# A change to a kernel

A Trainium2 kernel in raw Bass. Each change is traced through the code before it is run; then its result is given, and at the end why.

## The inputs

The reference program's inputs, by name, type and shape:

~~~text
L0_attn_x: float32 [8, 512, 128]
L0_attn_Wq: float32 [128, 128]
L0_attn_Wk: float32 [128, 128]
L0_attn_Wv: float32 [128, 128]
L0_attn_Wo: float32 [128, 128]
L0_attn_bo: float32 [128]
L0_ffn_Wr: float32 [128, 32]
L0_ffn_br: float32 [32]
L0_ffn_Wg_s: float32 [128, 64]
L0_ffn_bg_s: float32 [64]
L0_ffn_Wu_s: float32 [128, 64]
L0_ffn_bu_s: float32 [64]
L0_ffn_Wd_s: float32 [64, 128]
L0_ffn_bd_s: float32 [128]
L0_ffn_Wg: float32 [32, 128, 64]
L0_ffn_bg: float32 [32, 64]
L0_ffn_Wu: float32 [32, 128, 64]
L0_ffn_bu: float32 [32, 64]
L0_ffn_Wd: float32 [32, 64, 128]
L0_ffn_bd: float32 [32, 128]
L1_attn_w_qkv: float32 [128, 384]
L1_attn_w_out: float32 [128, 128]
L1_attn_b_out: float32 [128]
L1_attn_gamma: float32 [128]
L1_attn_beta: float32 [128]
L1_ffn_W1: float32 [8, 128, 512]
L1_ffn_b1: float32 [8, 512]
L1_ffn_W2: float32 [8, 512, 128]
L1_ffn_b2: float32 [8, 128]
L1_ffn_Wr: float32 [128, 8]
L1_ffn_br: float32 [8]
~~~

## The kernel

This version passes the check below. Parts that the changes do not touch are left out, as marked.

~~~python
from contextlib import ExitStack
import itertools
import numpy as np
import concourse.bass as bass
from concourse import mybir
ALU = mybir.AluOpType
ACT = mybir.ActivationFunctionType
AX_X = mybir.AxisListType.X
F32 = mybir.dt.float32
F32R = mybir.dt.float32r
BF16 = mybir.dt.bfloat16
U32 = mybir.dt.uint32
P = 128
D = 128
NB, S = 8, 512
NT = S // P
H, HD = 16, 8
# ... lines 18 to 22 left out
NJ = E1 * HC
# ... lines 24 to 40 left out
STAGES = ("ffn0", "attn0", "ffn0", "ffn1", "attn1", "ffn1")
# ... lines 42 to 47 left out
NW1_LOADS = 4
LOAD1 = NW1 * P // (NW1_LOADS * NB)
# ... lines 50 to 55 stand in the diff
DOWNS = ("down0", "down1", "down2")
TAIL = {
    ("ffn0", "ffn0"): ((0, "pe", "down0"), (1, "pe", "down1"), (2, "pe", "down2"), (3, "act", "y_out"), (4, "pe", "y_tok"), (5, "dve", "x_up")),
    ("attn0", "ffn0"): ((0, "pe", "down0"), (0, "pe", "down1"), (0, "pe", "down2"), (0, "act", "y_out"), (1, "pe", "y_tok"), (1, "dve", "x_up")),
    ("ffn1", "ffn0"): ((0, "pe", "down0"), (1, "pe", "down1"), (2, "pe", "down2"), (3, "act", "y_out"), (5, "pe", "y_tok"), (6, "dve", "x_up")),
    ("ffn1", "ffn1"): ((0, "pe", "down0"), (1, "pe", "down1"), (2, "pe", "down2"), (3, "dve", "combine"), (5, "pe", "y_tok"), (6, "dve", "x_up")),
    ("attn1", "ffn1"): ((0, "pe", "down0"), (0, "pe", "down1"), (0, "pe", "down2"), (0, "dve", "combine"), (0, "pe", "y_tok"), (0, "dve", "x_up")),
    ("attn0", "attn0"): ((1, "pe", "pv_2"), (4, "dve", "half"), (6, "dve", "fin"),
# ... lines 64 to 71 stand in the diff
QKV_STEPS = (("pool", "keep"), ("pe", "q"), ("act", "q_hi"), ("dve", "q_lo"), ("pe", "k"), ("act", "k_hi"), ("dve", "k_lo"), ("pe", "v"), ("act", "v_out"))
NORM_STEPS = (("dve", "ln_a"), ("dve", "ln_b"), ("pool", "rstd"), ("dve", "xn_a"), ("dve", "xn_b"), ("pe", "turn"), ("act", "hi"), ("dve", "lo"))
ROUTE_STEPS = (("pe", "logits"), ("act", "lgT"), ("pe", "lg"), ("act", "aff"), ("dve", "top_a"), ("dve", "top_b"), ("dve", "top_c"),
               ("act", "exp"), ("dve", "top_d"), ("pe", "wT"), ("act", "wT_out"))
PREP = {
    "ffn0": ((0, 0, 1, 2, 3, 4, 4, 5), (6, 6, 7, 7, 8, 9, 10, 10, 11, 12, 12)),
# ... lines 78 to 90 stand in the diff
W1_BEFORE = (4, 9, 12, 15)
HEADS_AT = (5, 7)
PC = 32
NROW = 3
PRING = 3
NS1 = NQ * NT
NF = 5
# ... lines 98 to 106 stand in the diff
LOAD = 1024
MAX_AT = (4, 9, 14, 19)
# ... lines 109 to 117 left out
        self.sem, self.per = sem, per
# ... lines 119 to 126 left out
SLOTS = {"ffn0": NPS, "attn0": NS0, "ffn1": NJ, "attn1": NS1}
BIAS_AT = 10
class AttnMemory:
    def __init__(self, which, alloc, part):
        def sb(name, shape, dt, stack=part):
            return alloc(name, shape, dt, stack)
        self.q_st = sb(which + "_q_st", [P, NQ, S], F32R)
# ... lines 134 to 140 stand in the diff
        self.attn = sb(which + "_attn", [P, NBLK, PC], F32)
        with ExitStack() as shared:
            stack = shared if which == "attn0" else part
            self.o_turn = sb(which + "_o_turn", [P, NBLK, PC], F32, stack)
            self.aT = sb(which + "_aT", [P, S], F32, stack)
# ... lines 146 to 155 stand in the diff
    with ctx:
        def sb(name, shape, dt, stack=ctx):
            return stack.enter_context(nc.sbuf_tensor(name, shape, dt))
        def sem(name):
            return ctx.enter_context(nc.semaphore(name))
        x = sb("x", [P, NB * NT, D], F32)
# ... lines 162 to 167 left out
        xn = sb("xn", [P, NT, D], F32)
# ... lines 169 to 174 left out
        y_ve, y_rstd = sb("y_ve", [P, NT], F32), sb("y_rstd", [P, NT], F32)
# ... lines 176 to 185 left out
        with ExitStack() as part:
            mem1 = AttnMemory("attn1", sb, part)
        w0_hi, w0_lo = sb("w0_hi", [P, NW0, P], F32R), sb("w0_lo", [P, NW0, P], F32R)
        aT_mix = mixed_sb
        with ExitStack() as part:
            mem0 = AttnMemory("attn0", sb, part)
        w1_hi, w1_lo = sb("w1_hi", [P, NW1, P], F32R), sb("w1_lo", [P, NW1, P], F32R)
        with ExitStack() as part:
            stage_w = sb("stage_w", [P, 4, LOAD], F32, part)
            stage_c = sb("stage_c", [P, C_SEL0], F32, part)
            stage_bd = sb("stage_bd", [96, D], F32, part)
        with ExitStack() as part:
# ... lines 198 to 207 stand in the diff
            mx = sb("mx", [P, NT, P], F32R, part)
        with ExitStack() as part:
            probs = sb("probs", [P, PRING, QUAD, S], F32, part)
        pair = [ctx.enter_context(nc.psum_tensor(f"pair{i}", [P, 2, S], F32)) for i in range(NPAIR)]
        bank6, bank7 = (ctx.enter_context(nc.psum_tensor(f"bank{i}", [P, S], F32)) for i in (6, 7))
        bank = [pair[i // 2][:, i % 2, :] for i in range(2 * NPAIR)] + [bank6, bank7]
# ... lines 214 to 222 left out
        lgT_ps, lgT_ready, lg_ps, aff_ready, wT_ps, wT_ready = map(sem, (
# ... lines 224 to 230 left out
        silu_ready, prod_ready, hid_ready = sem("silu_ready"), sem("prod_ready"), sem("hid_ready")
        hi_ready, lo_ready, h_used = sem("hi_ready"), sem("lo_ready"), sem("h_used")
        yT_ready, y_tok = sem("yT_ready"), sem("y_tok")
        x_done = sem("x_done")
        u1_ready, hid1_ready, hi1a_ready, hi1v_ready, lo1p_ready, lo1v_ready, h1_used = map(sem, (
            "u1_ready", "hid1_ready", "hi1a_ready", "hi1v_ready", "lo1p_ready", "lo1v_ready", "h1_used"))
        b2_ps, b2_folded = sem("b2_ps"), sem("b2_folded")
        ze_ready, acc_ready = map(sem, ("ze_ready", "acc_ready"))
        proj_ps, hi_cut, lo_cut, v_ready = map(sem, ("proj_ps", "hi_cut", "lo_cut", "v_ready"))
        v_put, zeroed = sem("v_put"), sem("zeroed")
        scr_w, st_in = sem("scratch_written"), [sem(f"stack_in{g}") for g in range(NQ)]
        init0, init1 = Steps(sem("init0_steps"), 3), Steps(sem("init1_steps"), 3)
        s_ready, k_zeroed, mx_zeroed = sem("s_ready"), sem("k_zeroed"), sem("mx_zeroed")
# ... lines 244 to 250 stand in the diff
        y_scaled, kept, x_biased, y_var, y_rstd_ready = map(sem, ("y_scaled", "kept", "x_biased", "y_var", "y_rstd_ready"))
        perm_out, mix_in = sem("perm_out"), sem("mix_in")
        out_sem = sem("out_sem")
        loads = []
        for src, hi, lo, n in ((w0, w0_hi, w0_lo, NW0 * P), (wa, wa_hi, wa_lo, 8 * P)):
# ... lines 256 to 266 left out
        class Chunk:
# ... lines 268 to 280 left out
            def G(self):
# ... lines 282 to 286 left out
            def gf(self):
                return self.stages_before("ffn") * NB + (self.c if self.kind[:3] == "ffn" else 0)
            @property
            def ga(self):
                return self.stages_before("attn") * NB + self.c
            @property
            def parity(self):
                return self.c % 2
            @property
            def half(self):
                return 0 if self.kind[:4] == "attn" else self.parity
            def before(self):
                if self.first:
                    return Chunk(self.s - 1, NB - 1) if self.s else None
                return Chunk(self.s, self.c - 1)
            def after(self):
# ... lines 303 to 309 left out
        def products(eng, o, w_hi_, w_lo_, v_hi, v_lo, start=True, stop=True, **kw):
            eng.matmul(o, w_hi_, v_hi, start=start, stop=False, **kw)
            eng.matmul(o, w_hi_, v_lo, start=False, stop=False, **kw)
            return eng.matmul(o, w_lo_, v_hi, start=False, stop=stop, **kw)
# ... lines 314 to 319 left out
        def prep_table(body_kind, kind, behind=""):
# ... lines 321 to 327 left out
        def run(eng, who, prep, tail_, main, between=None):
            def body(s, c):
                ch = Chunk(s, c)
                before, after = ch.before(), ch.after()
# ... lines 332 to 342 left out
            for s in range(len(STAGES)):
# ... lines 344 to 346 left out
                with eng.Fori(1, NB - 1) as c:
                    body(s, c)
                body(s, NB - 1)
            ch = Chunk(len(STAGES) - 1, NB - 1)
            for _, engine, step in TAIL[ch.kind, ch.kind]:
                if engine == who:
# ... lines 353 to 360 stand in the diff
            uses = NP // NWB * 2 * ch.stages_before("ffn0") * NB + E1 // NWB * ch.stages_before("ffn1") * NB
            mine, each = (NP // NWB, 2) if ch.kind == "ffn0" else (E1 // NWB, 1)
            return wb_in[i % NWB], 16 * (uses + each * (mine * ch.c + i // NWB + 1))
# ... lines 364 to 370 stand in the diff
                return p0_full, ch.g * NS0 + n + 1
            if what == "max":
                return q_full, NQ * ch.g + max_quad(n) + 1
            return s_used, ch.g * NS0 + n + AHEAD + 1
        def in_chunk(ch, use):
            return use[0] == "k" or not ch.last or use[1] < (NS0 - AHEAD if use[0] == "q" else MAX_AT[-1])
        def last_reader(ch, use):
# ... lines 378 to 385 left out
            return filled(ch.before(), USES[b])
        def pe_prep(eng, step, ch):
            w_hi_, w_lo_, blk, ne = (w0_hi, w0_lo, WR0, E0) if ch.kind == "ffn0" else (w1_hi, w1_lo, WR1, E1)
            if step == "turn":
                eng.wait_ge(ln_steps.sem, ch.G * 13 + 13)
                after_attn = ch.first and ch.s and STAGES[ch.s - 1][:4] == "attn"
                if ch.kind[:4] == "attn" and not ch.first or after_attn:
# ... lines 393 to 399 stand in the diff
                    if not ch.first and ch.before().first and ch.s and STAGES[ch.s - 1][:4] == "attn":
                        eng.wait_ge(x_done, ONE + ch.G - 1)
                for t in range(NT):
                    ins = eng.transpose(bank7[:, t * P:(t + 1) * P], xn[:, t, :], ident[:, :])
                ins.then_inc(xnT_ps, 1)
            if step == "logits":
                eng.wait_ge(xnT_lo_ready, ch.G + 1)
                if ch.s == FIRST1 and ch.first:
                    eng.wait_ge(w1_lo_done, ONE + 1)
                products(eng, bank7[:, :], w_hi_[:, blk, :], w_lo_[:, blk, :],
                         xnT_hi[:, ch.half, :], xnT_lo[:, ch.half, :]).then_inc(lgT_ps, 1)
            if step == "lg":
                eng.wait_ge(lgT_ready, ch.gf + 1)
                settle(eng)
                for t in range(NT):
                    ins = eng.transpose(bank7[:, t * ne:(t + 1) * ne], lgT[0:ne, t * P:(t + 1) * P], ident[0:ne, 0:ne])
                ins.then_inc(lg_ps, 1)
# ... lines 417 to 422 stand in the diff
            if step == "q":
                eng.wait_ge(xnT_lo_ready, ch.G + 1)
            if step in ("k", "v"):
                eng.wait_ge(lo_cut, 2 * ch.ga + "qkv".index(step))
            if step in ("q", "k"):
                i = "qk".index(step)
                products(eng, bank7[:, :], wa_hi[:, ch.layer, i, :], wa_lo[:, ch.layer, i, :],
                         xnT_hi[:, ch.half, :], xnT_lo[:, ch.half, :]).then_inc(proj_ps, 1)
            if step == "v":
                for t in range(NT):
                    ts = slice(t * P, (t + 1) * P)
                    ins = products(eng, bank7[:, ts], xnT_hi[:, ch.half, ts], xnT_lo[:, ch.half, ts],
                                   wa_hi[:, ch.layer, 2, :], wa_lo[:, ch.layer, 2, :])
                ins.then_inc(proj_ps, 1)
        def down0(eng, ch, p):
# ... lines 438 to 441 left out
            ins = products(eng, bank[5][:, :], w0_hi[:, DOWN0 + p, :], w0_lo[:, DOWN0 + p, :],
# ... lines 443 to 457 left out
        def pv0(eng, ch, quad, part):
            if part == 0:
                eng.wait_ge(v_put, NQ * ch.ga + quad + 1)
            if part == 0 and quad % 2 == 0 and not ch.first:
                eng.wait_ge(o_turned, 2 * ch.ga + quad // 2)
            elif part == 0 and quad == 2:
                eng.wait_ge(o_turned, 2 * ch.ga + 1)
            eng.wait_ge(p0_masked, ch.g * NS0 + quad * NF + (2, 4, 5)[part])
            for kb in ((0,), (1, 3), (2,))[part]:
                q0 = kb * P
                for j in range(QUAD):
                    fill = (j // 2, 2 + j // 2, 4)[part]
                    at = (0, P if kb == 1 else 0, 256 * (j // 2))[part]
                    ins = eng.matmul(bank6[PC * j:PC * (j + 1), q0:S], mem0.v_st[:, kb, quad, j, :],
# ... lines 472 to 486 stand in the diff
            mem = ch.mem
            if step in DOWNS:
                if ch.kind == "ffn0":
                    down0(eng, ch, NPS - LAG + DOWNS.index(step))
                else:
                    down1(eng, ch, NJ - LAG + DOWNS.index(step))
            if step == "y_tok":
                if ch.kind == "ffn0":
                    eng.wait_ge(yT_ready, ch.g + 1)
                else:
                    eng.wait_ge(acc_ready, ROUND + ch.g * E1 + E1)
                eng.wait_ge(x_done, ONE + ch.G)
                if ch.s == FIRST1 - 1 and ch.last or ch.s == FIRST1 and ch.first:
                    eng.wait_ge(b2_folded, 1)
                for t in range(NT):
# ... lines 502 to 514 stand in the diff
                else:
# ... lines 516 to 522 stand in the diff
            base = ROUND + ch.g * NPS
            eng.wait_ge(hid_ready, base + reader(p, NGATE, NPS))
            xh, xl = xnT_hi[:, ch.half, :], xnT_lo[:, ch.half, :]
            products(eng, gate_bank(p)[:, :], w0_hi[:, GATE0 + p, :], w0_lo[:, GATE0 + p, :], xh, xl).then_inc(g_ready, 1)
            eng.wait_ge(prod_ready, base + reader(p, 2, NPS))
            products(eng, bank[2 + p % 2][:, :], w0_hi[:, UP0 + p, :], w0_lo[:, UP0 + p, :], xh, xl).then_inc(u_ready, 1)
            if p >= LAG:
                down0(eng, ch, p - LAG)
        def pe_ffn1(eng, ch, j):
            if j == 0 and ch.s == FIRST1 and ch.first:
                eng.wait_ge(w1_lo_done, ONE + NW1_LOADS * NB)
                eng.wait_ge(x_done, ONE + ch.G - 1)
                for e in range(E1):
                    shifted = range(e * HC + 1, (e + 1) * HC, 2)
                    for i, (k, w) in enumerate(itertools.product(shifted, (w1_hi, w1_lo))):
                        ins = eng.matmul(bank6[:, e:e + 1], w[:, DOWN1 + k, :].bitcast(F32), bias[:, B1 + k:B1 + k + 1],
# ... lines 539 to 549 left out
        def heads_in(fill):
            which = Q_FILLS[fill][0]
            return range(QUAD) if which is None else (2 * which, 2 * which + 1)
        def scores_by_query(eng, ch, f, b):
# ... lines 554 to 562 left out
            for half in range(2):
# ... lines 564 to 569 left out
                ins = eng.matmul(o, identb, neg if fill < 2 else neg.unsqueeze(1).broadcast_to([P, 2, P]),
                                 start=False, stop=True, skip_group_check=True)
            ins.then_inc(s_ready, 1)
        def scores_by_key(eng, ch, f, b):
# ... lines 574 to 576 left out
            for j in heads_in(fill):
                at0 = 256 * (j // 2) if fill == NF - 1 else 0
                for i, (kb, at) in enumerate(K_FILLS[fill][1]):
                    w, at = S - kb * P, at + at0
                    ins = eng.matmul(pair[b][:, j % 2, at:at + w], mem0.k_one[:, quad, j, kb * P:(kb + 1) * P],
                                     mem0.q_st[:, quad, kb * P:S], start=(i == 0 and at0 == 0), stop=True, skip_group_check=True)
            ins.then_inc(st_ready, 1)
        def maxima_to_rows(eng, ch, quad, b):
            eng.wait_ge(neg_max.sem, 2 * (NQ * ch.g + quad + 1))
            eng.matmul(pair[b][:, 0, :], ident_r[:, :], mem0.q_st[:, quad, :], start=True, stop=False, skip_group_check=True)
            for t in range(NT):
                ins = eng.matmul(pair[b][:, 0, t * P:(t + 1) * P], mx[:, t, :], ident_r[:, :], start=False, stop=True, skip_group_check=True)
            ins.then_inc(q_ps, 1)
        def pe_attn0(eng, ch, n):
# ... lines 591 to 615 left out
            if n == NF - 1 and ch.first:
                eng.wait_ge(x_done, ONE + ch.s * NB)
# ... lines 618 to 622 left out
        def pe_attn1(eng, ch, n):
            quad, kb, i = n // NT, n % NT, ch.g * NS1 + n
            if kb == 0:
# ... lines 626 to 638 stand in the diff
                eng.wait_ge(xnT_ps, ONE + ch.G + 1)
                eng.activation(xnT_hi[:, ch.half, :], bank7[:, :], ACT.Copy).then_inc(xnT_hi_ready, 1)
            if step == "lgT":
                eng.wait_ge(lgT_ps, ch.gf + 1)
                eng.wait_ge(w_out, 16 * ch.gf)
                eng.activation(lgT[0:ne, :], bank7[0:ne, :], ACT.Identity, bias=bias[0:ne, br:br + 1]).then_inc(lgT_ready, 1)
            if step == "aff":
                eng.wait_ge(lg_ps, ch.gf + 1)
                src = bank7[:, 0:NT * ne].rearrange("p (t e) -> p t e", e=ne)
                eng.activation(aff[:, :, 0:ne], src, ACT.Sigmoid if ch.kind == "ffn0" else ACT.Copy).then_inc(aff_ready, 1)
# ... lines 649 to 662 left out
        def act_tail(eng, step, ch):
            mem = ch.mem
# ... lines 665 to 695 left out
        def act_ffn1(eng, ch, j):
# ... lines 697 to 699 left out
            if j % 2 == 0:
                i, half = j // 2, NJ // 2
# ... lines 702 to 712 left out
        def act_attn0(eng, ch, n):
            quad, fill = n // NF, n % NF
            if n == 0 and ch.first:
                rows_to_stack(eng, ch, 0, ring(("max", MAX_AT[-1] - NS0)))
                eng.wait_ge(x_done, ONE + ch.s * NB)
            if n in MAX_AT and in_chunk(ch, ("max", n)):
                rows_to_stack(eng, ch if max_quad(n) < NQ else ch.after(), max_quad(n) % NQ, ring(("max", n)))
            if quad or not ch.first:
                eng.wait_ge(pv0_done, 3 * (NQ * ch.g + quad - 1) + 1 + fill // 2)
            eng.wait_ge(st_ready, ch.g * NS0 + n + 1)
            eng.activation(probs0[:, fill, :, :], pair[ring(("k", n))][:, :, :], ACT.Exp).then_inc(p0_full, 1)
        def act_attn1(eng, ch, n):
            i = ch.g * NS1 + n
# ... lines 726 to 735 stand in the diff
                st.begin(ch.G)
                if ch.s:
                    eng.wait_ge(x_done, ONE + ch.G - NB + 1)
# ... lines 739 to 748 left out
            if step in ("xn_a", "xn_b"):
# ... lines 750 to 752 left out
                before = ch.before()
# ... lines 754 to 883 left out
        def dve_ffn1(eng, ch, j):
            if j % 2 == 1:
# ... lines 886 to 893 left out
                eng.scalar_tensor_tensor(h_lo[:, j % NH1, :], bank[j % 3][:, :], floor, h_hi[:, j % NH1, :].bitcast(F32),
                                         ALU.max, ALU.subtract).then_inc(lo1v_ready, 1)
# ... lines 896 to 898 left out
        def take_half(eng, ch, half):
            mem, n = ch.mem, 2 * ch.ga + half
            if ch.causal:
                eng.wait_ge(pv0_done, 3 * (NQ * ch.g + 2 * half + 2))
# ... lines 903 to 909 stand in the diff
            eng.transpose(mem.o_turn[:, :, :].rearrange("p n c -> p (n c)"), src[:, :]).then_inc(o_turned, 1)
            eng.wait_ge(o_turned, n + 1)
            o = mem.o_turn[:, :, 0:2 * VC].rearrange("p n (g c) -> p n g c", c=VC)
            if ch.causal:
                eng.reciprocal(rden[:, 1, :, :], o[:, :, :, HD]).then_inc(rden_ready, 1)
            else:
                eng.tensor_scalar(rden[:, 0, :, :], o[:, :, :, HD], KERN_EPS, None, ALU.add).then_inc(eps_added, 1)
                eng.wait_ge(eps_added, 2 * ch.g + half + 1)
# ... lines 918 to 924 left out
        def finish(eng, ch):
            mem = ch.mem
# ... lines 927 to 934 left out
        def maximum(eng, ch, f, b):
# ... lines 936 to 938 left out
            src = pair[b]
# ... lines 940 to 961 left out
        def dve_attn0(eng, ch, n):
# ... lines 963 to 970 left out
            elif not ch.last:
                maximum(eng, ch.after(), f - NS0, ring(("q", n)))
            if n == HALF_AT["attn0"]:
                take_half(eng, ch, 0)
        def dve_attn1(eng, ch, n):
            i = ch.g * NS1 + n
# ... lines 977 to 986 stand in the diff
            if step == "x_up":
                eng.wait_ge(y_tok, ch.gf + 1)
                settle(eng)
                eng.scalar_tensor_tensor(xs_of(ch), bank6[:, :].rearrange("p (t d) -> p t d", d=D), 0.5, xs_of(ch),
                                         ALU.mult, ALU.add).then_inc(x_done, 1)
            if step == "half":
                take_half(eng, ch, 1)
            if step == "fin":
                finish(eng, ch)
            if step == "aT_lo":
# ... lines 997 to 1003 stand in the diff
                eng.tensor_tensor(xs_of(ch), ob, xs_of(ch), ALU.add).then_inc(x_done, 1)
            if step == "y_norm":
                st = tail
# ... lines 1007 to 1013 stand in the diff
                    v = st.mark(eng.bn_stats(y_stats[:, t, :], xk[:, t, :]))
                eng.wait_ge(st.sem, v)
                settle(eng)
                for t in range(NT):
                    v = st.mark(eng.bn_aggr(y_mv[:, t, :], y_stats[:, t, :]))
# ... lines 1019 to 1025 stand in the diff
                                                    ALU.subtract, ALU.mult))
                tail.end()
        def pool_prep(eng, step, ch):
            if step == "rstd":
                eng.wait_ge(ln_steps.sem, ch.G * 13 + 9)
                eng.tensor_tensor(rstd[:, :], ve[:, :], mhalf[:, :], ALU.pow).then_inc(rstd_ready, 1)
            if step == "keep":
# ... lines 1033 to 1039 stand in the diff
        def pool_tail(eng, step, ch):
            if step == "y_rstd":
                eng.wait_ge(y_var, ch.g + 1)
# ... lines 1043 to 1049 stand in the diff
                eng.tensor_tensor(xs_of(ch), xs_of(ch), xk, ALU.add).then_inc(x_done, 1)
        def put_values(eng, ch, quad):
            if ch is None or ch.kind[:4] != "attn":
                return
            if quad == 0:
                eng.wait_ge(v_ready, ch.ga + 1)
# ... lines 1056 to 1086 left out
        def pool_main(eng, ch, slot):
# ... lines 1088 to 1104 left out
                                      ALU.subtract).then_inc(lo1p_ready, 1)
            else:
# ... lines 1107 to 1113 stand in the diff
                    rows_ = [r for r in range(NROW) if (r == (1 if i == 0 else 2)) == (part == 1)]
                    for r in rows_:
                        eng.dma_start(stacks[i, :, r * HD:(r + 1) * HD, :],
                                      ch.mem.parts[:, i, part, :].bitcast(F32)).then_inc(scr_w, 16)
        def read_stacks(eng, ch, g):
            if g == 0:
# ... lines 1120 to 1136 stand in the diff
            heads = mixed[bass.ds(ch.ga, 1), :, :].rearrange("g (a j d) s -> g j a d s", j=QUAD, d=HD)[0]
            for j in range(QUAD):
                eng.dma_start(heads[j], ch.mem.aT[PC * j:PC * (j + 1), :]).then_inc(perm_out, 16)
        def heads_back(eng, ch):
            eng.wait_ge(perm_out, 64 * (ch.ga + 1))
            settle(eng)
            eng.wait_ge(aT_lo_ready, ch.ga)
            settle(eng)
            eng.dma_start(mixed_sb[:, :].rearrange("p (h r) -> p h r", h=H),
                          mixed[bass.ds(ch.ga, 1), :, :].rearrange("g (h d) (q r) -> g (d q) h r", d=HD, q=GQ)[0]).then_inc(mix_in, 16)
        def store_weights(eng, ch):
# ... lines 1148 to 1150 left out
            eng.dma_start(weights[bass.ds(ch.gf, 1), 0:ne, :].rearrange("g e s -> (g e) s"), lgT[0:ne, :]).then_inc(w_out, 16)
        def spread(eng, ch, i):
            if i == 0:
                eng.wait_ge(w_out, 16 * (ch.gf + 1))
            before = ch.before()
            if i >= NWB:
                if ch.kind == "ffn0":
                    eng.wait_ge(prod_ready, ROUND + ch.g * NPS + i - NWB + 1)
                else:
                    eng.wait_ge(ze_ready, ROUND + ch.g * E1 + i - NWB + 1)
            elif before is not None and before.kind == "ffn0":
                eng.wait_ge(prod_ready, ROUND + before.g * NPS + NP - NWB + i + 1)
            elif before is not None and before.kind == "ffn1":
                eng.wait_ge(ze_ready, ROUND + before.g * E1 + E1 - NWB + i + 1)
            settle(eng)
            experts = (2 * i, 2 * i + 1) if ch.kind == "ffn0" else (i,)
            n = P // len(experts)
            for k, e in enumerate(experts):
                src = weights[bass.ds(ch.gf, 1), e:e + 1, :].rearrange("g e s -> (g e) s").broadcast_to([n, S])
                eng.dma_start(wb[n * k:n * (k + 1), i % NWB, :], src).then_inc(weights_in(ch, i)[0], 16)
        def shared_weights(eng, ch):
# ... lines 1172 to 1174 left out
            src = weights[bass.ds(ch.gf, 1), 0:E0, :].rearrange("g e s -> (g e) s")
# ... lines 1176 to 1179 left out
        def dma_body(eng, s, c):
            ch = Chunk(s, c)
            before, after = ch.before(), ch.after()
# ... lines 1183 to 1197 left out
            if ch.kind == "attn0":
# ... lines 1199 to 1201 left out
                if before.kind == "attn0":
                    heads_out(eng, before)
                if not ch.last:
                    read_stacks(eng, after, 1)
                if before.kind == "attn0":
                    heads_back(eng, before)
# ... lines 1208 to 1216 stand in the diff
                for i in range(NWB):
                    spread(eng, after, i)
# ... lines 1219 to 1253 left out
        def _(eng):
            for counts in (lo_ready, lo1p_ready):
                eng.sem_inc(counts, ROUND)
            eng.memset(mhalf[:, :], -0.5).then_inc(pool_init, 1)
            eng.memset(mixed_sb[:, :], 0.0).then_inc(zeroed, 1)
            eng.memset(mem0.aT[:, :], 1.0).then_inc(zeroed, 1)
            eng.wait_ge(zeroed, 2)
            eng.memset(hs[I0:P, :], 0.0).then_inc(hs_zeroed, 1)
            eng.wait_ge(pool_init, 1)
            eng.wait_ge(hs_zeroed, 1)
# ... lines 1264 to 1270 stand in the diff
            eng.activation(cbf[:, :], stage_c[:, :], ACT.Copy).then_inc(const_ready, 1)
            for n, (_, hi, _, cols) in enumerate(loads):
                eng.wait_ge(w_in[n % 4], 16 * (n // 4 + 1) + (16 * QUAD if n == len(loads) - 1 else 0))
# ... lines 1274 to 1276 left out
            def main(eng, ch, slot):
# ... lines 1278 to 1281 left out
                elif ch.kind == "attn1":
# ... lines 1283 to 1285 left out
            run(eng, "act", act_prep, act_tail, main)
        @block.vector
# ... lines 1288 to 1294 stand in the diff
                eng.memset(iota8[:, :, e], float(e)).then_inc(const_ready, 1)
            eng.tensor_scalar(nb1[:, :], bias[:, B1:B1 + NJ], -1.0, None, ALU.mult).then_inc(const_ready, 1)
# ... lines 1297 to 1302 left out
            eng.tensor_tensor(w0_lo[bd_rows, DOWN0 + NP, :], stage_bd[bd_rows, :], w0_hi[bd_rows, DOWN0 + NP, :].bitcast(F32),
                              ALU.subtract).then_inc(bd_lo_done, 1)
# ... lines 1305 to 1310 stand in the diff
                    eng.wait_ge(st.sem, v)
                    values_ones(st, mem1)
                    st.end()
                if s + 1 < len(STAGES) and STAGES[s + 1] == "attn0":
# ... lines 1315 to 1378 left out
    for part in range(NPART):
# ... lines 1380 to 1402 left out
~~~

## The check

Each version is built for the chip and then run in the instruction-level simulator with its race detector on. The run must end, and the outputs must be finite and agree with the reference within bounds. A version can fail by a data race, a semaphore race, a deadlock, NaN or inf, wrong values, a read of memory that it has not written, or a refusal by the build. The simulator fills memory that was never written with NaN and refuses most reads of bytes that still belong to an earlier tile. The race detector takes semaphore waits and drains, with what follows from them, as order. Queue order serves between TensorE's matmuls and transposes, except in the row-tile case below; on another engine it does not order a compute instruction's write after an earlier compute instruction's read, whatever the distance. It also counts as data races, when nothing orders them, two engines on one PSUM bank and 32-partition quadrant, reads included; two matmuls from different row tiles of one tiling mode into one bank and quadrant; and two Pool instructions in which different Q7 cores both read or both write the same 16 partitions, the cores being counted from each operand's start partition. A wait on an engine's compute instruction covers its earlier compute instructions. Most reads of SBUF or PSUM bytes last written under another tensor's name are refused, padding included.

## Change 1, to the kernel above

~~~diff
--- before.py
+++ after.py
@@ -50,6 +50,7 @@
 VC = HD + 1
 QUAD = 4
 NQ = H // QUAD
+KRING = 2
 NBLK = S // 32
 ONE = 1
 ROUND = 16
@@ -64,8 +65,8 @@
                          (16, "act", "aT_hi"), (17, "dve", "aT_lo"), (18, "pe", "proj"), (19, "dve", "res")),
     ("ffn0", "attn0"): ((0, "pe", "pv_2"), (0, "dve", "half"), (0, "dve", "fin"),
                         (7, "act", "aT_hi"), (7, "dve", "aT_lo"), (8, "pe", "proj"), (9, "dve", "res")),
-    ("attn1", "attn1"): ((0, "pe", "pv_last"), (1, "dve", "half"), (2, "dve", "fin"), (3, "act", "aT_hi"),
-                         (4, "dve", "aT_lo"), (6, "pe", "proj"), (7, "dve", "y_norm"), (8, "pool", "y_rstd"), (9, "dve", "y_scale"), (10, "pool", "y_add")),
+    ("attn1", "attn1"): ((2, "dve", "half"), (3, "dve", "fin"), (4, "act", "aT_hi"), (5, "dve", "aT_lo"), (8, "pe", "proj"),
+                         (9, "dve", "y_norm"), (10, "pool", "y_rstd"), (12, "dve", "y_scale"), (13, "pool", "y_add")),
     ("ffn1", "attn1"): ((0, "pe", "pv_last"), (0, "dve", "half"), (0, "dve", "fin"), (3, "act", "aT_hi"),
                         (3, "dve", "aT_lo"), (5, "pe", "proj"), (7, "dve", "y_norm"), (8, "pool", "y_rstd"), (10, "dve", "y_scale"), (11, "pool", "y_add")),
 }
@@ -78,13 +79,13 @@
     "ffn0 after attn0": ((4, 4, 5, 8, 8, 10, 10, 11), (12, 12, 13, 13, 13, 13, 14, 14, 14, 15, 15)),
     "attn0": ((0, 0, 0, 1, 1, 2, 2, 3), (5, 5, 6, 6, 7, 7, 7, 8, 9, 11, 11)),
     "ffn1": ((4, 5, 6, 8, 9, 12, 12, 14), (16, 16, 18, 18, 19, 20, 21, 23, 24, 26, 26)),
-    "attn1": ((0, 0, 1, 2, 2, 3, 3, 3), (8, 8, 9, 9, 10, 10, 10, 11, 12, 13, 13)),
+    "attn1": ((0, 0, 0, 1, 1, 2, 3, 3), (5, 5, 6, 6, 8, 8, 9, 9, 11, 13, 13)),
 }
 QKV_AT = {
     "ffn0": (None, 11, 11, 11, 12, 12, 12, 13, 14),
     "attn0": (None, 4, 4, 5, 6, 6, 7, 8, 8),
     "ffn1": (14, 17, 17, 18, 19, 19, 20, 21, 21),
-    "attn1": (11, 4, 4, 4, 5, 5, 5, 7, 7),
+    "attn1": (11, 4, 4, 4, 5, 5, 5, 6, 6),
 }
 FIRST_PUT = {"ffn0": 16, "ffn1": 25}
 W1_AT = (5, 8, 11, 14)
@@ -98,9 +99,10 @@
 NS0 = NQ * NF
 AHEAD = 8
 NPAIR = 3
-HEAD_ORDER = (0, 2, 1, 3)
-ACT_THIRD = (0, 2, 4, 6, 8, 10)
-HALF_AT = {"attn0": 13, "attn1": 9}
+NP1 = 2 * NS1
+LAG1 = 2
+ACT_BOTH = (0, 2, 9, 10, 12)
+HALF_AT = {"attn0": 13, "attn1": 10}
 PUT_AT = {"attn0": (11, 13, 18, 3), "attn1": (9, 10, 13, 1)}
 Q_FILLS = ((0, ((3, 0),)), (1, ((3, 0),)), (0, ((2, 0), (0, 384))), (1, ((2, 0), (0, 384))), (None, ((1, 0),)))
 K_FILLS = ((0, ((0, 0),)), (1, ((0, 0),)), (0, ((1, P), (3, 0))), (1, ((1, P), (3, 0))), (None, ((2, 0),)))
@@ -134,7 +136,7 @@
         if which == "attn0":
             self.k_one = sb("k_one", [P, NQ, QUAD, S], F32R)
         else:
-            self.k_st = sb(which + "_k_st", [P, NQ, S], F32R)
+            self.k_one = sb("attn1_k_one", [P, KRING, QUAD, S], F32R)
         self.parts = sb(which + "_parts", [P, 2, 2, S], F32R)
         self.v_tok = sb(which + "_v_tok", [P, NT, NQ, QUAD, HD], F32)
         self.v_st = sb(which + "_v_st", [P, NT, NQ, QUAD, PC], F32)
@@ -146,10 +148,10 @@
         self.aT_hi, self.aT_lo = sb(which + "_aT_hi", [P, S], F32R), sb(which + "_aT_lo", [P, S], F32R)
         if which == "attn0":
             self.rmax = sb("rmax", [P, 2, NT, QUAD], F32)
-        else:
-            self.xk = sb("attn1_xk", [P, 2, NT, D], F32)
-def act_heads(n):
-    return (0, 1, 3) if n in ACT_THIRD else (0, 1)
+def taken_by(m):
+    return "act" if m % 2 == 0 or m // 2 in ACT_BOTH else "dve"
+def taken(m, who):
+    return sum(taken_by(i) == who for i in range(m))
 def build(nc, x_in, w0, w1, wa, biases, bd3, rows, consts, out, scratch, mixed):
     nc.disable_value_cache = True
     ctx = ExitStack()
@@ -198,10 +200,12 @@
             prod = sb("prod", [P, 2, S], F32, part)
             hid = sb("hid", [P, NHID, S], F32, part)
             h_hi, h_lo = sb("h_hi", [P, NH0, S], F32R, part), sb("h_lo", [P, NH0, S], F32R, part)
-            gate = sb("gate", [P, S], F32, part)
             wb = sb("wb", [P, NWB, S], F32, part)
-            hs = sb("hs", [P, S], F32, part)
-            stage_w1 = sb("stage_w1", [P, LOAD1], F32, part)
+            with ExitStack() as first_layer:
+                gate = sb("gate", [P, S], F32, first_layer)
+                hs = sb("hs", [P, S], F32, first_layer)
+                stage_w1 = sb("stage_w1", [P, LOAD1], F32, first_layer)
+            attn1_xk = sb("attn1_xk", [P, 2, NT, D], F32, part)
         zed = prod
         with ExitStack() as part:
             probs0 = sb("probs0", [P, NF, 2, S], F32, part)
@@ -244,7 +248,8 @@
         s_used, neg_max = sem("s_used"), Steps(sem("neg_max_steps"), 2)
         q_ps, q_full = sem("q_ps"), sem("q_full")
         st_ready, p0_full, p0_masked, pv0_done = map(sem, ("st_ready", "p0_full", "p0_masked", "pv0_done"))
-        s1_ps, p1_ready, pv1_done = sem("s1_ps"), [sem(f"p1_ready{j}") for j in range(QUAD)], sem("pv1_done")
+        s1_ps, pv1_done = sem("s1_ps"), sem("pv1_done")
+        p1_ready = {"act": sem("p1_act_ready"), "dve": sem("p1_dve_ready")}
         o_turned, eps_added, rden_ready, attn_ready = map(sem, ("o_turned", "eps_added", "rden_ready", "attn_ready"))
         aT_ready, aT_hi_ready, aT_lo_ready, o_ps = map(sem, ("aT_ready", "aT_hi_ready", "aT_lo_ready", "o_ps"))
         tail = Steps(sem("tail_steps"), 13)
@@ -353,8 +358,6 @@
                     tail_(eng, step, ch)
         def xs_of(ch):
             return x[:, bass.ds(ch.c * NT, NT), :]
-        def tail_bank(ch):
-            return bank[4] if ch.kind == "attn1" and not ch.last else bank7
         def gate_bank(p):
             return bank[(0, 1, 4)[p % NGATE]]
         def weights_in(ch, i):
@@ -364,7 +367,7 @@
         def row_of(i):
             return row[:, i, :].unsqueeze(1).broadcast_to([P, NT, D])
         def stacks_in(ch):
-            return 32 * (ch.ga + 1) + 48 * (ch.g + 1 if ch.causal else NB)
+            return 80 * (ch.ga + 1)
         def filled(ch, use):
             what, n = use
             if what == "k":
@@ -393,7 +396,7 @@
                     eng.wait_ge(v_ready, ch.stages_before("attn") * NB if after_attn else ch.ga)
                     if ch.kind == "attn0" and ch.before().first:
                         eng.wait_ge(x_done, ONE + ch.G - 1)
-                    elif ch.kind == "attn0" or after_attn and STAGES[ch.s - 1] == "attn0":
+                    else:
                         eng.wait_ge(x_done, ONE + ch.G - 2)
                 elif not ch.very_first:
                     eng.wait_ge(wT_ready, ch.gf if ch.kind[:3] == "ffn" else ch.stages_before("ffn") * NB)
@@ -417,6 +420,8 @@
             if step == "wT":
                 st = top0 if ch.kind == "ffn0" else top1
                 eng.wait_ge(st.sem, ch.g * st.per + st.per)
+                if ch.first and ch.s and STAGES[ch.s - 1] == "attn1":
+                    eng.wait_ge(tail.sem, 13 * (NB - 2) + 1)
                 for t in range(NT):
                     ins = eng.transpose(bank7[0:ne, t * P:(t + 1) * P], wgt[:, t, 0:ne], ident[:, :])
                 ins.then_inc(wT_ps, 1)
@@ -472,15 +477,21 @@
                                      probs0[:, fill, j % 2, at:at + S - q0], start=(quad % 2 == 0 and kb == 0),
                                      stop=(quad % 2 == 1 and kb == 2), skip_group_check=True)
             ins.then_inc(pv0_done, 1)
+        def taken_wait(ch, m):
+            who, back = taken_by(m % NP1), 0 if m >= 0 else 1
+            return p1_ready[who], ROUND + (ch.g - back) * taken(NP1, who) + taken(m % NP1 + 1, who)
         def pv1(eng, ch, n):
             quad, kb, i = n // NT, n % NT, ch.g * NS1 + n
             if kb == 0:
                 eng.wait_ge(v_put, NQ * ch.ga + quad + 1)
+            if n == 0 and ch.first:
+                eng.wait_ge(x_done, ONE + ch.s * NB)
             if kb == 0 and quad % 2 == 0:
-                eng.wait_ge(o_turned, 2 * ch.ga - 1 + quad // 2)
+                eng.wait_ge(o_turned, 2 * ch.ga + quad // 2)
+            for h in range(2):
+                eng.wait_ge(*taken_wait(ch, 2 * n + h))
             for j in range(QUAD):
-                eng.wait_ge(p1_ready[j], ROUND + i + 1)
-                ins = eng.matmul(bank[5 + quad // 2][PC * j:PC * (j + 1), :], mem1.v_st[:, kb, quad, j, :],
+                ins = eng.matmul(bank6[PC * j:PC * (j + 1), :], mem1.v_st[:, kb, quad, j, :],
                                  probs[:, n % PRING, j, :], start=(n % 8 == 0), stop=(n % 8 == 7))
             ins.then_inc(pv1_done, 1)
         def pe_tail(eng, step, ch):
@@ -502,13 +513,14 @@
                     ins = eng.transpose(bank6[:, t * P:(t + 1) * P], yT[:, t * P:(t + 1) * P], ident[:, :])
                 ins.then_inc(y_tok, 1)
             if step == "pv_last":
-                pv1(eng, ch, NS1 - 1)
+                for n in range(NS1 - LAG1, NS1):
+                    pv1(eng, ch, n)
             if step == "pv_2":
                 pv0(eng, ch, NQ - 1, 2)
             if step == "proj":
                 eng.wait_ge(aT_lo_ready, ch.ga + 1)
-                if ch.kind == "attn1" and not ch.last:
-                    eng.wait_ge(x_done, ONE + ch.G)
+                if ch.kind == "attn1" and isinstance(ch.c, int) and ch.c == NB - 2:
+                    eng.wait_ge(aff_ready, ch.gf + 1)
                 elif ch.last or ch.causal and isinstance(ch.c, int) and ch.c == NB - 2:
                     eng.wait_ge(wT_ready, ch.gf + 1)
                     eng.wait_ge(x_done, ONE + ch.G)
@@ -516,7 +528,7 @@
                     eng.wait_ge(v_ready, ch.ga + 3)
                 for t in range(NT):
                     ts = slice(t * P, (t + 1) * P)
-                    ins = products(eng, tail_bank(ch)[:, ts], mem.aT_hi[:, ts], mem.aT_lo[:, ts],
+                    ins = products(eng, bank7[:, ts], mem.aT_hi[:, ts], mem.aT_lo[:, ts],
                                    wa_hi[:, ch.layer, WO, :], wa_lo[:, ch.layer, WO, :])
                 ins.then_inc(o_ps, 1)
         def pe_ffn0(eng, ch, p):
@@ -626,13 +638,18 @@
                 eng.wait_ge(st_in[quad], stacks_in(ch))
             if n == 0 and ch.first:
                 eng.wait_ge(ze_ready, ROUND + ch.stages_before("ffn1") * NB * E1)
-            for j in HEAD_ORDER:
-                rows_ = slice(PC * j, PC * j + NROW * HD)
-                eng.wait_ge(p1_ready[j], ROUND + i)
-                eng.matmul(bank[j][:, :], mem1.k_st[rows_, quad, kb * P:(kb + 1) * P], mem1.q_st[rows_, quad, :],
-                           start=True, stop=True).then_inc(s1_ps, 1)
-            if n:
-                pv1(eng, ch, n - 1)
+            for h in range(2):
+                m = 2 * n + h
+                if m >= NPAIR or not ch.first:
+                    eng.wait_ge(*taken_wait(ch, m - NPAIR if m >= NPAIR else max(k for k in range(NP1) if k % NPAIR == m) - NP1))
+                for j in range(2):
+                    ins = eng.matmul(pair[m % NPAIR][:, j, :], mem1.k_one[:, quad % KRING, 2 * h + j, kb * P:(kb + 1) * P],
+                                     mem1.q_st[:, quad, :], start=True, stop=True)
+                ins.then_inc(s1_ps, 1)
+            if n >= LAG1:
+                pv1(eng, ch, n - LAG1)
+            elif not ch.first:
+                pv1(eng, ch.before(), n - LAG1 + NS1)
         def act_prep(eng, step, ch):
             ne, br = (E0, BR0) if ch.kind == "ffn0" else (E1, BR1)
             if step == "hi":
@@ -726,10 +743,11 @@
             if n == 0 and ch.first:
                 eng.wait_ge(x_done, ONE + ch.s * NB)
             eng.wait_ge(pv1_done, ROUND + i - PRING + 1)
-            for j in HEAD_ORDER:
-                if j in act_heads(n):
-                    eng.wait_ge(s1_ps, i * QUAD + HEAD_ORDER.index(j) + 1)
-                    eng.activation(probs[:, n % PRING, j, :], bank[j][:, :], ACT.Relu).then_inc(p1_ready[j], 1)
+            for m in (2 * n, 2 * n + 1):
+                if taken_by(m) == "act":
+                    eng.wait_ge(s1_ps, ch.g * NP1 + m + 1)
+                    eng.activation(probs[:, n % PRING, 2 * (m % 2):2 * (m % 2) + 2, :], pair[m % NPAIR][:, :, :], ACT.Relu).then_inc(
+                        p1_ready["act"], 1)
         def dve_prep(eng, step, ch):
             if step == "ln_a":
                 st = ln_steps
@@ -903,7 +921,7 @@
                 src = bank6
             else:
                 eng.wait_ge(pv1_done, ROUND + ch.g * NS1 + (2 * half + 2) * NT)
-                src = bank[5 + half]
+                src = bank6
             eng.wait_ge(attn_ready, n)
             if ch.causal and half:
                 eng.wait_ge(x_done, ONE + ch.G)
@@ -977,10 +995,11 @@
             if n == HALF_AT["attn1"]:
                 take_half(eng, ch, 0)
             eng.wait_ge(pv1_done, ROUND + i - PRING + 1)
-            for j in HEAD_ORDER:
-                if j not in act_heads(n):
-                    eng.wait_ge(s1_ps, i * QUAD + HEAD_ORDER.index(j) + 1)
-                    eng.tensor_scalar(probs[:, n % PRING, j, :], bank[j][:, :], 0.0, None, ALU.max).then_inc(p1_ready[j], 1)
+            for m in (2 * n, 2 * n + 1):
+                if taken_by(m) == "dve":
+                    eng.wait_ge(s1_ps, ch.g * NP1 + m + 1)
+                    eng.tensor_scalar(probs[:, n % PRING, 2 * (m % 2):2 * (m % 2) + 2, :], pair[m % NPAIR][:, :, :], 0.0, None,
+                                      ALU.max).then_inc(p1_ready["dve"], 1)
         def dve_tail(eng, step, ch):
             if step == "combine":
                 combine(eng, ch, E1 - 1)
@@ -997,7 +1016,7 @@
                 eng.wait_ge(aT_hi_ready, ch.ga + 1)
                 eng.tensor_tensor(ch.mem.aT_lo[:, :], (mixed_sb if ch.causal else ch.mem.aT)[:, :],
                                   ch.mem.aT_hi[:, :].bitcast(F32), ALU.subtract).then_inc(aT_lo_ready, 1)
-            ob = tail_bank(ch)[:, :].rearrange("p (t d) -> p t d", d=D)
+            ob = bank7[:, :].rearrange("p (t d) -> p t d", d=D)
             if step == "res" and ch.causal:
                 eng.wait_ge(o_ps, ch.ga + 1)
                 eng.wait_ge(x_biased, ch.ga + 1)
@@ -1007,7 +1026,7 @@
                 st.begin(ch.g)
                 eng.wait_ge(o_ps, ch.ga + 1)
                 eng.wait_ge(kept, ch.g + 1)
-                xk = mem1.xk[:, ch.parity, :, :]
+                xk = attn1_xk[:, ch.parity, :, :]
                 v = st.mark(eng.tensor_tensor(xk, ob, xk, ALU.add))
                 eng.wait_ge(st.sem, v)
                 for t in range(NT):
@@ -1019,7 +1038,7 @@
                 eng.wait_ge(st.sem, v)
                 eng.tensor_scalar(y_ve[:, :], y_mv[:, :, 1], LN_EPS, None, ALU.add).then_inc(y_var, 1)
             if step == "y_scale":
-                xk = mem1.xk[:, ch.parity, :, :]
+                xk = attn1_xk[:, ch.parity, :, :]
                 eng.wait_ge(y_rstd_ready, ch.g + 1)
                 for t in range(NT):
                     v = tail.mark(eng.tensor_scalar(xk[:, t, :], xk[:, t, :], y_mv[:, t, 0:1], y_rstd[:, t:t + 1],
@@ -1033,7 +1052,7 @@
                 eng.wait_ge(ln_steps.sem, ch.G * 13 + 13)
                 if not ch.first:
                     eng.wait_ge(x_done, ONE + ch.G - 1)
-                eng.tensor_tensor(mem1.xk[:, ch.parity, :, :], xn[:, :, :], row_of(1), ALU.add).then_inc(kept, 1)
+                eng.tensor_tensor(attn1_xk[:, ch.parity, :, :], xn[:, :, :], row_of(1), ALU.add).then_inc(kept, 1)
             if step == "put":
                 for quad in range(NQ):
                     put_values(eng, ch, quad)
@@ -1043,7 +1062,7 @@
                 eng.tensor_tensor(y_rstd[:, :], y_ve[:, :], mhalf[:, :], ALU.pow).then_inc(y_rstd_ready, 1)
             if step == "y_add":
                 eng.wait_ge(tail.sem, 13 * ch.g + 13)
-                xk = mem1.xk[:, ch.parity, :, :]
+                xk = attn1_xk[:, ch.parity, :, :]
                 eng.tensor_tensor(xk, xk, row_of(2), ALU.mult).then_inc(y_scaled, 1)
                 eng.wait_ge(y_scaled, ch.g + 1)
                 eng.wait_ge(x_biased, ch.ga + 1)
@@ -1107,7 +1126,7 @@
                 pool_attn(eng, ch, slot)
         def write_stacks(eng, ch):
             if not ch.first or not ch.causal:
-                eng.wait_ge(st_in[NQ - 1], stacks_in(ch) - (80 if ch.causal else 32))
+                eng.wait_ge(st_in[NQ - 1], stacks_in(ch) - 80)
             for i in range(2):
                 for part in range(2):
                     eng.wait_ge(lo_cut if part else hi_cut, 2 * ch.ga + i + 1)
@@ -1120,17 +1139,15 @@
                 eng.wait_ge(scr_w, 32 + (ch.ga + 1) * 2 * NROW * 16)
             if not ch.first and ch.causal:
                 eng.wait_ge(st_ready, (ch.g - 1) * NS0 + (g + 1) * NF)
-            elif not ch.first:
-                eng.wait_ge(s1_ps, ((ch.g - 1) * NS1 + (g + 1) * NT) * QUAD)
-            if ch.causal and ch.first and g == 0:
-                eng.wait_ge(k_zeroed, H)
+            elif not ch.first or not ch.causal and g >= KRING:
+                eng.wait_ge(s1_ps, (ch.g * NS1 + (g - KRING + 1) * NT) * 2)
+            if ch.first and g == 0:
+                eng.wait_ge(k_zeroed, H + (0 if ch.causal else KRING))
             q_src, k_src = (stacks[i, g * QUAD:(g + 1) * QUAD, :, :] for i in range(2))
             eng.dma_start(ch.mem.q_st[:, g, :].bitcast(F32), q_src.rearrange("h r s -> (h r) s")).then_inc(st_in[g], 16)
-            if ch.causal:
-                for j in range(QUAD):
-                    eng.dma_start(mem0.k_one[PC * j:PC * (j + 1), g, j, :].bitcast(F32), k_src[j]).then_inc(st_in[g], 16)
-            else:
-                eng.dma_start(mem1.k_st[:, g, :].bitcast(F32), k_src.rearrange("h r s -> (h r) s")).then_inc(st_in[g], 16)
+            for j in range(QUAD):
+                eng.dma_start(ch.mem.k_one[PC * j:PC * (j + 1), g if ch.causal else g % KRING, j, :].bitcast(F32),
+                              k_src[j]).then_inc(st_in[g], 16)
         def heads_out(eng, ch):
             eng.wait_ge(aT_ready, ch.ga + 1)
             settle(eng)
@@ -1208,9 +1225,12 @@
                 if not ch.last:
                     for g in range(2, NQ):
                         read_stacks(eng, after, g)
-            elif after is not None and after.kind[:4] == "attn":
+            if ch.kind == "attn1":
+                for g in range(KRING, NQ):
+                    read_stacks(eng, ch, g)
+            if ch.kind != "attn0" and after is not None and after.kind[:4] == "attn":
                 write_stacks(eng, after)
-                for g in range(NQ):
+                for g in range(NQ if after.causal else KRING):
                     read_stacks(eng, after, g)
             if after is not None and after.kind[:3] == "ffn":
                 store_weights(eng, after)
@@ -1264,7 +1284,7 @@
             run(eng, "pool", pool_prep, pool_tail, pool_main)
         @block.scalar
         def _(eng):
-            for counts in (silu_ready, hid1_ready, p1_ready[0], p1_ready[1]):
+            for counts in (silu_ready, hid1_ready, p1_ready["act"]):
                 eng.sem_inc(counts, ROUND)
             eng.wait_ge(small_in, 64)
             eng.activation(ident_r[:, :], stage_c[:, C_ID:C_ID + P], ACT.Copy).then_inc(const_ready, 1)
@@ -1288,7 +1308,7 @@
         def _(eng):
             for counts in (x_done, w1_lo_done):
                 eng.sem_inc(counts, ONE)
-            for counts in (prod_ready, hid_ready, ze_ready, acc_ready, lo1v_ready, p1_ready[2], p1_ready[3]):
+            for counts in (prod_ready, hid_ready, ze_ready, acc_ready, lo1v_ready, p1_ready["dve"]):
                 eng.sem_inc(counts, ROUND)
             eng.wait_ge(small_in, 64)
             for e in range(E1):
@@ -1305,6 +1325,8 @@
             def ones(s):
                 if s + 1 < len(STAGES) and STAGES[s + 1] == "attn1":
                     eng.wait_ge(x_done, ONE + s * NB)
+                    for i in range(KRING):
+                        eng.memset(mem1.k_one[:, i, :, :].bitcast(F32), 0.0).then_inc(k_zeroed, 1)
                     st = init1
                     st.begin(0)
                     v = st.mark(eng.memset(mem1.v_st[:, :, :, :, :], 0.0))
~~~

### Trace

1. Hunks in order.
- Constants: `KRING = 2`, `NP1 = 2 * NS1 = 32`, `LAG1 = 2`, `ACT_BOTH`, `HALF_AT["attn1"] = 10`. `PRING = 3` is unchanged.
- Schedules: `TAIL`, `PREP` and `QKV_AT` for attn1 move slots; ("attn1","attn1") loses `pv_last`.
- `AttnMemory`: attn1 `k_st` becomes `k_one` [P, 2, 4, S]; `xk` leaves it. `taken_by`/`taken` replace `act_heads`.
- FFN part: `gate`, `hs`, `stage_w1` go to a sub-stack, and `attn1_xk` follows over their bytes.
- Semaphores: four `p1_ready` become two, keyed by engine.
- `tail_bank` goes; attn1 `proj` uses bank7. `turn`, `wT` and `proj` waits change.
- `stacks_in` is 80 per chunk.
- `pv1`: only bank6, lag two, `taken_wait`. `pe_attn1`: scores two heads at a time into `pair[m % 3]`.
- ACT and DVE attn1 mains take whole pairs; `take_half` reads bank6.
- Stack loads: `k_one` ring, groups 2 and 3 loaded inside their own chunk; DVE zeroes `mem1.k_one`.

2. Does mem1 still fit over w0? Bytes per partition: q_st 8192, k_one 16384, parts 8192, v_tok 2048, v_st 8192, attn 2048, o_turn 2048, aT 2048, aT_hi and aT_lo 4096, together 53248. The old sum was 53248 - 8192 + 4096 = 49152. `w0_hi` and `w0_lo` are NW0 × 1024 bytes together, and NW0 is left out. If it is 52, the fit is exact. Nothing printed shows an overflow.

3. Is `attn1_xk` safe where it lies? It is 4096 bytes, the size of `gate` plus `hs`. The names suggest those serve the first layer only. `keep` writes it on Pool after `ln_steps` of the new chunk, so before any read of it by `y_norm`, which waits for `kept`. Whether it lies above the 24576 bytes of `probs` depends on NHID, NH0 and NWB, which are left out. Left open.

4. Stack loads. Each group adds 16 + 4·16 = 80 to `st_in[g]`, matching `stacks_in`. In `read_stacks` g = 2 of the first chunk waits for `s1_ps` at (0 + 4)·2 = 8, which is all of quad 0 at two increments per slot, so ring slot 0 is free. g = 3 waits for 16. For the next chunk (g count 1), group 0 waits for (16 - 4)·2 = 24, quad 2's end, the last user of slot 0; group 1 waits for 32. Those fit. PE quad 2 then waits for `st_in[2]`, whose load needs only quad 0, so there is no cycle.

5. Zeros of `k_one`: rows outside each head's 32-row block come from the two DVE memsets, which add 2 to `k_zeroed`; the first attn1 load waits for H + 2 = 18. They start after `x_done` ≥ ONE + 24, past the last x_up of stage 2, which follows PE's w0 products. Closed by `eng.wait_ge(k_zeroed, H + (0 if ch.causal else KRING))` for ordering of memset against loads.

6. Score banks. Pair m % 3 was last used by m - 3. For m = 0, 1, 2 of a later chunk the previous users are 30, 31, 29, and `max(k for k in range(NP1) if k % NPAIR == m) - NP1` gives -2, -1, -3. `taken_wait` turns these into the previous chunk's counts: `m % NP1` is 30, 31, 29 and `ch.g - 1` is taken. The PSUM pairs are therefore reused in order.

7. bank6. `pv1` n = 0 waits for `o_turned` ≥ 2·ga, the previous chunk's second half; n = 8 waits for 2·ga + 1. DVE transposes half 0 at slot 10 after eight pv's; pv 7 is issued in PE slot 9 and pv 8 in PE slot 10 after its scores. DVE waits for nothing from pv 8 before that, so no deadlock shows. Half 1 comes at slot 2 of the next chunk, after pv 14 and pv 15 in PE slots 0 and 1. That holds too.

8. The probability ring. ACT and DVE write `probs[:, n % PRING, ...]` and `pv1` reads `probs[:, n % PRING, j, :]`. The index is n, not the running i. Both writers wait for `eng.wait_ge(pv1_done, ROUND + i - PRING + 1)`. In a middle trip, n = 7: slot 1, last used by n = 4, and the wait asks for i - 2 pv's done, which covers n = 4. Good.

At a chunk boundary: NS1 = 16 and 15 % 3 = 0, so n = 15 uses slot 0; n = 0 of the next chunk uses slot 0 again. With g = 1, i = 16, the wait is ROUND + 14, which covers pv 0 to 13 of the previous chunk. pv 14 (slot 2) and pv 15 (slot 0) are not covered. Does anything else hold ACT back until pv 15 is done?

9. ACT's other wait at n = 0 is `s1_ps` ≥ g·32 + 1 for m = 0 and + 2 for m = 1; `ACT_BOTH` holds 0, so ACT takes both. In PE slot 0 these score matmuls come before `pv1(eng, ch.before(), n - LAG1 + NS1)`, that is pv 14, and pv 15 comes only in PE slot 1. So `s1_ps` orders neither. `act_attn1` has no further wait for a chunk that is not first, and the attn1 tail gives ACT nothing before slot 4. The removed `(0, "pe", "pv_last")` was the old way for pv 15 to be issued in slot 0, and the lag is now two.

10. What happens. PE slot 1 first does m = 2 and m = 3. m = 3 needs `taken_wait(ch, 0)`, ACT's write of m = 0 of the new chunk. That write fills `probs[:, 0, 0:2, :]`, and only afterwards does PE issue pv 15, which reads the same bytes. For heads 0 and 1, pv 15 thus always reads the new chunk's scores: ordered, but wrong.

For heads 2 and 3, ACT's m = 1 writes `probs[:, 0, 2:4, :]`. PE does not wait for m = 1 before pv 15: m = 2 needs 29 of the old chunk, m = 3 needs 0, and pv 15 itself needs 30 and 31 of the old chunk. ACT does not wait for pv 15. The write and the PE read of j = 2, 3 have no order either way: a data race on SBUF.

11. Could the writer of m = 31 hide this? DVE's old write is before m = 1's scores through `taken_wait(ch, -1)`, so only write against write is ordered; the PE read stays loose. Slot 2 for n = 2 is fine: its wait asks for i - 2 = 16, so pv 15 is done. The fault lies only at n = 0 of each attn1 chunk after the first.

12. Remaining places. `combine`, `lgT` and route waits are untouched. The bank7 handover through `turn`, with `x_done` ≥ ONE + G - 2, waits for the chunk two back, whose `y_norm` read bank7 earlier. `proj` in a middle chunk waits for `v_ready` at ga + 3, so the following projections are out of bank7.

13. Forecast. Steps 8 to 10 give a fault on every schedule: `probs` slot 0 is overwritten by ACT at n = 0 before pv 15 has read it. Heads 2 and 3 form an unordered read and write, which the race detector should report at the second attn1 chunk, before any output is compared. Heads 0 and 1 would also give wrong values. The unseen sizes in steps 2 and 3 are only possible trouble. The data race is expected first.

Verdict before the run: it fails with a data race (chance of passing: 4 in 100).

### Result

The version failed with a data race.

~~~text
RaceCondition: Single-core race (core 0)
READ(probs) without proper synchronization with prior op WRITE(probs) which is Activation instruction #1226, but this READ is only synchronized with Activation instructions through #1225.
Prior Instruction I-6178 : ACT Activation wait:S[s1_ps]>=R[Activation_tmp_6175] out=[dt.float32@probs_set+1024:[[6144, 128], [1, 1024]]] in=[dt.float32@pair1_set:[[1024, 128], [1, 1024]], 0, 1, 0] func=ActivationFunctionType.Relu  update:S[p1_act_ready]++1
Current Instruction I-21798 :  PE Matmult out=[dt.float32@bank6_set+32768:[[512, 32], [1, 512]]] in=[dt.float32@probs_set+1024:[[6144, 128], [1, 512]], dt.float32@attn1_v_st_set+1984:[[2048, 128], [1, 32]]] start_tensor_calc=False stop_tensor_calc=True tile_size=(128, 32) tile_position=(0, 64) 
~~~

## Trying a fix

Step 10 found it: Activation #1226 is the m = 1 write of slot 0, and I-21798, tile_position (0, 64), is pv 15 reading head 2. The repair issues pv 15 in slot 0 and makes ACT await it. Separately, `keep` at 11 awaits Pool's later `y_add`; it moves to 14.

~~~diff
--- before.py
+++ after.py
@@ -86,5 +86,5 @@
     "attn0": (None, 4, 4, 5, 6, 6, 7, 8, 8),
     "ffn1": (14, 17, 17, 18, 19, 19, 20, 21, 21),
-    "attn1": (11, 4, 4, 4, 5, 5, 5, 6, 6),
+    "attn1": (14, 4, 4, 4, 5, 5, 5, 6, 6),
 }
 FIRST_PUT = {"ffn0": 16, "ffn1": 25}
@@ -649,6 +649,7 @@
             if n >= LAG1:
                 pv1(eng, ch, n - LAG1)
-            elif not ch.first:
-                pv1(eng, ch.before(), n - LAG1 + NS1)
+            elif n == 0 and not ch.first:
+                for k in range(NS1 - LAG1, NS1):
+                    pv1(eng, ch.before(), k)
         def act_prep(eng, step, ch):
             ne, br = (E0, BR0) if ch.kind == "ffn0" else (E1, BR1)
@@ -743,5 +744,5 @@
             if n == 0 and ch.first:
                 eng.wait_ge(x_done, ONE + ch.s * NB)
-            eng.wait_ge(pv1_done, ROUND + i - PRING + 1)
+            eng.wait_ge(pv1_done, ROUND + (i if n == 0 else i - PRING + 1))
             for m in (2 * n, 2 * n + 1):
                 if taken_by(m) == "act":
~~~

In slot 0 scores m = 0, 1 and pv 14, 15 need only old takings, so ACT's wait for pv 15 closes no cycle. Slot 14 puts `keep` after `y_add` at 13, which supplies its `x_done` and frees the same parity of `attn1_xk`. The remaining risk is a hidden fault, such as the unseen sizes around `attn1_xk` or a left-out wait on `kept`. Chance of passing: 72 in 100.

The patched version passed the check.

The pass bears out both repairs together; neither repair ran alone, and the patched version was not run on a chip. The patch cures the overwrite: pv 15 is issued after the first scores, and ACT's count for n = 0 covers it. It gives up part of `LAG1` at each chunk boundary, where ACT's first taking now waits for pv 14 and 15. The forecast's `kept` wait lies in left-out lines.

## Why change 1 failed

The deciding rule, that a read must be synchronised with another engine's write of the same bytes, is the message's. Previously `(0, "pe", "pv_last")` likely stood ahead of the new scores, so `s1_ps` covered pv 15; the order in `run` is left out.

The second fault's rule: a wait hangs if its count needs an increment that comes later on its own queue, as with Pool's `keep` at 11 and `y_add` at 13 (this hang was not reached in a run).

The code alone settles chip harm: heads 0 and 1 are overwritten before pv 15 on every schedule.

The trace in hindsight. The forecast was right. Steps 8 to 10 decided it, and the message names their very pair.
Step 12 is false: "route waits are untouched"; `wT`, a route step, gains `eng.wait_ge(tail.sem, 13 * (NB - 2) + 1)`, as step 1 itself noted. Its "chunk two back" is also off by one counted from the chunk that `turn` prepares: `x_done` reaches ONE + G - 2 when chunk G - 3 is done.
Missed: `keep` at 11 behind `y_add` at 13 on Pool.
Steps 2 and 3 rested on left-out sizes, and the "52" was a guess; the race settles neither doubt, but the patched version, with the same `mem1`, `probs` and `attn1_xk`, passed, so neither is a fault under the check.
Heads 0 and 1, the other harm named in step 10, are also mended in the patched version, since ACT's first write waits for pv 15.

To carry over. When a consumer's lag grows across a loop boundary, recompute the ring slot of the last trip against the first trip of the next round, since 16 is no multiple of 3. When tail slots move later, recheck each same-queue wait on what they increment.
